# A change to a kernel

A Trainium2 kernel in raw Bass. Each change is traced through the code before it is run; then its result is given, and at the end why.

## The inputs

From the reference program:

~~~python
kernel_name = 'mk_prb_d1_jaxref_r8_989fe9'
_drawn_inputs = setup_inputs
def setup_inputs(seed: int=0):
    np.random.seed(seed)
    _w = jnp.asarray
    def _L0_attn_setup():
        import jax, jax.numpy as jnp
        import numpy as np
        H = 16
        TOPK_RATIO = 0.05
        LN_EPS = 1e-05
        def _layernorm(t, gamma, beta):
            mu = t.mean(-1, keepdims=True)
            var = t.var(-1, keepdims=True)
            return (t - mu) * jax.lax.rsqrt(var + LN_EPS) * gamma + beta
        key = jax.random.key(seed)
        ks = jax.random.split(key, 4)
        B, N, C = (2, 256, 128)
        x = jax.random.normal(ks[0], (B, N, C), dtype=jnp.float32)
        Wqkv = jax.random.normal(ks[1], (3 * C, C), dtype=jnp.float32) * (1.0 / np.sqrt(C))
        Wproj = jax.random.normal(ks[2], (C, C), dtype=jnp.float32) * (1.0 / np.sqrt(C))
        return {'x': x, 'Wqkv': Wqkv, 'bqkv': jnp.zeros((3 * C,), jnp.float32), 'q_gamma': jnp.ones((C // H,), jnp.float32), 'q_beta': jnp.zeros((C // H,), jnp.float32), 'k_gamma': jnp.ones((C // H,), jnp.float32), 'k_beta': jnp.zeros((C // H,), jnp.float32), 'alpha': jnp.full((H,), 0.5, jnp.float32), 'Wproj': Wproj, 'bproj': jnp.zeros((C,), jnp.float32)}
    _L0_attn_in = _L0_attn_setup()
    def _L0_ffn_setup():
        import jax, jax.numpy as jnp
        import numpy as np
        NUM_OPS, B, T, D = (8, 8, 64, 128)
        key = jax.random.key(seed)
        k1, k2, k3, k4 = jax.random.split(key, 4)
        x = jax.random.normal(k1, (B, T, D), dtype=jnp.float32)
        W = jax.random.normal(k2, (NUM_OPS, D, D), dtype=jnp.float32) * 0.02
        b = jnp.zeros((NUM_OPS, D), dtype=jnp.float32)
        logits = 0.001 * jax.random.normal(k3, (NUM_OPS,), dtype=jnp.float32)
        u = jax.random.uniform(k4, (NUM_OPS,), dtype=jnp.float32, minval=1e-06, maxval=1.0 - 1e-06)
        return {'x': x, 'W': W, 'b': b, 'logits': logits, 'u': u}
    _L0_ffn_in = _L0_ffn_setup()
    _d = {'L0_attn_x': _L0_attn_in['x'], 'L0_attn_Wqkv': _L0_attn_in['Wqkv'], 'L0_attn_bqkv': _L0_attn_in['bqkv'], 'L0_attn_q_gamma': _L0_attn_in['q_gamma'], 'L0_attn_q_beta': _L0_attn_in['q_beta'], 'L0_attn_k_gamma': _L0_attn_in['k_gamma'], 'L0_attn_k_beta': _L0_attn_in['k_beta'], 'L0_attn_alpha': _L0_attn_in['alpha'], 'L0_attn_Wproj': _L0_attn_in['Wproj'], 'L0_attn_bproj': _L0_attn_in['bproj'], 'L0_ffn_W': _L0_ffn_in['W'], 'L0_ffn_b': _L0_ffn_in['b'], 'L0_ffn_logits': _L0_ffn_in['logits'], 'L0_ffn_u': _L0_ffn_in['u']}
    _x0 = _d['L0_attn_x']
    _d['L0_attn_x'] = jax.random.normal(jax.random.fold_in(jax.random.key(seed), 1), (32, 256, 128), dtype=_x0.dtype)
    del _x0
    return _d
def setup_inputs(seed=0):
    import zlib
    import numpy as np
    out = dict(_drawn_inputs(seed))
    spreads = {'L0_attn_bqkv': (0.0, 0.1),
     'L0_attn_q_gamma': (1.0, 0.2),
     'L0_attn_q_beta': (0.0, 0.1),
     'L0_attn_k_gamma': (1.0, 0.2),
     'L0_attn_k_beta': (0.0, 0.8),
     'L0_attn_alpha': (0.5, 0.6),
     'L0_attn_bproj': (0.0, 0.1),
     'L0_ffn_b': (0.0, 0.1)}
    factors = {}
    for name, (base, spread) in spreads.items():
        noise = np.random.default_rng([zlib.crc32(name.encode()), seed]).standard_normal(out[name].shape)
        drawn = base * np.exp(spread * noise) if base else spread * noise
        out[name] = jnp.asarray(drawn.astype(out[name].dtype))
    for name, factor in factors.items():
        out[name] = (out[name] * factor).astype(out[name].dtype)
    return out
~~~

## The kernel

This version passes the check below. Parts that the changes do not touch are left out, as marked.

~~~python
from contextlib import ExitStack
import numpy as np
import concourse.bass as bass
from concourse import mybir
F32 = mybir.dt.float32
BF16 = mybir.dt.bfloat16
ALU = mybir.AluOpType
ACT = mybir.ActivationFunctionType
AX_X = mybir.AxisListType.X
P = 128
H = 16
D = 8
C = H * D
N = 256
NT = N // P
TOPK = max(1, int(N * 0.05))
LN_EPS = 1e-5
SUM_EPS = 1e-8
Z_EPS = 1e-6
SCORE_SCALE = float(1.0 / np.sqrt(np.float32(D)))
UNITS = H // 2
TILES = 4
QUADS = H // 4
VW = 32
VA = D + 1
REMOVED = -1.0
HUGE = float(2 ** 40)
PARTS = 3
SLOTS = [(0, 0), (0, 1), (0, 2), (1, 0), (1, 1), (1, 2), (2, 0), (2, 1)]
SLOTS_OF = ((slice(0, 3), slice(3, 6), slice(6, 8)), (slice(0, 8, 3), slice(1, 8, 3), slice(2, 8, 3)))
ROWS = len(SLOTS) * D
POOL_TILES = 3
RING = 8
FIRST = 2
X_STEPS = 5
QK_STEPS = 3
def wait(engine, semaphore, value):
    if isinstance(value, int) and value <= 0:
        return None
    return engine.wait_ge(semaphore, value)
def wait_alone(engine, semaphore, value, passed):
    w = wait(engine, semaphore, value)
    if w is not None:
        w.then_inc(passed, 1)
def build(nc, x, Wqkv, bqkv, q_gamma, q_beta, k_gamma, k_beta, alpha, Wproj, bproj, W, bW, logits, u, y):
    B = x.shape[0]
    OPS = W.shape[0]
# ... lines 48 to 51 left out
    scratch = nc.dram_tensor("part_slots", (2, H * ROWS, N), BF16, kind="Internal").ap()
    x_t = x.rearrange("b (t p) c -> b p t c", p=P)
    y_t = y.rearrange("b (t p) c -> b p t c", p=P)
    def exists(batch):
        return not isinstance(batch, int) or 0 <= batch < B
    with ExitStack() as ctx:
        def sb(name, shape, dt=F32):
            return ctx.enter_context(nc.sbuf_tensor(name, shape, dt))
        def ps(name, shape, dt=F32):
            return ctx.enter_context(nc.psum_tensor(name, shape, dt))
        def sem(name):
            return ctx.enter_context(nc.semaphore(name))
# ... lines 64 to 75 left out
        b_out = sb("b_out", [1, C])
        w_ops = sb("w_ops", [P, OPS, C])
        b_ops = sb("b_ops", [1, OPS, C])
        w_sel = sb("w_sel", [P, C])
        b_sel = sb("b_sel", [1, C])
        gate = sb("gate", [P, 12, OPS])
        gamma_in = sb("gamma_in", [P, 2, D])
        beta_in = sb("beta_in", [P, 2, D])
        gamma = sb("gamma", [P, 2, H, D])
        beta = sb("beta", [P, 2, H, D])
        mix = sb("mix", [P, 4, H])
        x_sb = sb("x_sb", [P, 2, NT, C])
        stats = sb("stats", [P, NT, 6])
        x_mv = sb("x_mv", [P, NT, 2])
        x_ln = sb("x_ln", [P, NT])
        x_shift = sb("x_shift", [P, 2, NT])
        x_rsqrt = sb("x_rsqrt", [P, 4, NT])
        xn = sb("xn", [P, NT, C])
        xnT = sb("xnT", [P, 2, N])
        qk_sq = sb("qk_sq", [P, NT * 2 * C])
        qk_raw = sb("qk_raw", [P, NT * 2 * C])
        qk_ss = sb("qk_ss", [P, NT * 2 * H])
        qk_ln = sb("qk_ln", [P, NT * 2 * H])
        qk_rsqrt = sb("qk_rsqrt", [P, 4, NT * 2 * H])
        qk_a = sb("qk_a", [P, NT * 2 * C])
        qk_b = sb("qk_b", [P, NT * 2 * C])
        qkn = sb("qkn", [P, NT * 2 * C])
        qkT = sb("qkT", [P, 2, N])
        residue = sb("residue", [P, 2, 2, N])
        part = sb("part", [P, PARTS, 2, N], BF16)
        q_slots = sb("q_slots", [P, 2, UNITS, N], BF16)
        k_slots = sb("k_slots", [P, 2, UNITS, N], BF16)
        d_max = sb("d_max", [P, NT * 2 * H])
        d_sub = sb("d_sub", [P, NT * 2 * C])
        q_exp = sb("q_exp", [P, 2, NT, C])
        k_exp = sb("k_exp", [P, NT, C])
        k_sum = sb("k_sum", [P, NT * H])
        k_rec = sb("k_rec", [P, NT * H])
        k_feat = sb("k_feat", [P, NT, C])
        v_aug = sb("v_aug", [P, 2, NT, H, VW])
        kv = sb("kv", [P, H, VA])
        qfT = sb("qfT", [P, N])
        lin_z = sb("lin_z", [P, 2, NT, H])
        lin = sb("lin", [P, 2, NT, C])
        ffn = sb("ffn", [P, NT, C])
        x_res = sb("x_res", [P, NT, C])
        base = sb("base", [P, 2, NT, C])
# ... lines 123 to 125 left out
        next8 = sb("next8", [P, RING, TILES, 8])
        rest = sb("rest", [P, TILES, N])
        e = sb("e", [P, RING, TILES, N])
        below = sb("below", [P, RING, TILES, N], BF16)
        kept = sb("kept", [P, 4, 2, NT, N])
        z = sb("z", [P, 2, NT, H])
        oT = sb("oT", [P, 2, QUADS, N])
        den = sb("den", [P, 3, NT, H])
        o_sparse = sb("o_sparse", [P, NT, C])
        o_sum = sb("o_sum", [P, NT, C])
        osT = sb("osT", [P, N])
        proj = sb("proj", [P, NT, C])
        out_sb = sb("out_sb", [P, NT, C])
        score_ps = ps("score_ps", [P, 2, 2, NT, N])
        turn_ps = ps("turn_ps", [P, 2, NT, N])
        pv_ps = ps("pv_ps", [P, 512])
        work_ps = ps("work_ps", [P, 512])
        names = """const_loaded w_loaded gate_loaded even_x_loaded odd_x_loaded res_loaded y_stored pool_const pool_step ident_ready setup_v setup_a setup_p gate_step
            scores_ready top_ready rest_ready next_ready drop_ready e8_ready waits_passed
            exp_done below_pool below_act turn_ready turn_copied pv_ready pv_copied
            x_stats x_mean x_rsqrt_step x_rsqrt_ready x_newton xn_ready
            w_xT xT_copied w_qk_ready sq_ready raw_ready ss_ready qk_rsqrt_step qk_rsqrt_ready qk_newton
            n_step qkn_ready w_qkT qkT_copied part_ready residue_ready slots_written first_loaded slots_loaded
            dmax_ready dsub_ready dexp_ready ksum_ready krec_ready feat_ready
            w_v_ready v_copied w_kv kv_ready w_qfT qfT_copied w_lin linz_step lin_ready
            w_ffn ffn_copied base_ready
            w_turn den_step osp_ready osum_ready w_osT osT_copied w_proj_ready proj_copied
            y_ready""".split()
        s = {n: sem(n) for n in names}
        x_loaded = (s["even_x_loaded"], s["odd_x_loaded"])
        block = ctx.enter_context(nc.Block())
        def iterations(engine, body):
            first, last = 2, B - 2
            for it in range(-2, first):
                body(it, it % 2)
            with engine.Fori(first, last - 1, 2) as i:
                body(i, 0)
                body(i + 1, 1)
            for it in range(last, B + 2):
                body(it, it % 2)
        assert B % 2 == 0 and B >= 6
        @block.sync
        def _(sp):
            sp.dma_start(x_sb[:, 0], x_t[0]).then_inc(x_loaded[0], 16)
            for i, src in enumerate((Wqkv[0:P], Wqkv[P:2 * P], Wqkv[2 * P:3 * P], Wproj)):
                sp.dma_start(w_in[:, i, :], src).then_inc(s["w_loaded"], 16)
            sp.dma_start(b_row[:, :], bqkv.rearrange("(o c) -> o c", o=1)).then_inc(s["const_loaded"], 16)
            sp.dma_start(b_out[:, :], bproj.rearrange("(o c) -> o c", o=1)).then_inc(s["gate_loaded"], 16)
# ... lines 174 to 182 left out
            def store(it):
                if exists(it - 2):
                    wait_alone(sp, s["y_ready"], it - 1, s["waits_passed"])
                    sp.dma_start(y_t[it - 2], out_sb[:]).then_inc(s["y_stored"], 16)
            def body(it, par):
                nxt = 1 - par
                if exists(it + 2) and not (isinstance(it, int) and it < 0):
                    wait_alone(sp, s["xn_ready"], NT * (it + 1), s["waits_passed"])
                    sp.dma_start(x_sb[:, par], x_t[it + 2]).then_inc(x_loaded[par], 16)
                if exists(it):
                    wait_alone(sp, s["base_ready"], it, s["waits_passed"])
                    sp.dma_start(x_res[:], x_t[it]).then_inc(s["res_loaded"], 16)
                if exists(it + 1):
                    wait_alone(sp, s["first_loaded"], 32 * (it + 1), s["waits_passed"])
                    wait_alone(sp, s["slots_loaded"], 32 * (it + 1), s["waits_passed"])
                    for p in range(PARTS):
                        wait_alone(sp, s["part_ready"], PARTS * (it + 1) + p + 1, s["waits_passed"])
                        for side in range(2):
                            slots = SLOTS_OF[side][p]
                            n = len(range(len(SLOTS))[slots])
                            dst = scratch[side].rearrange("(c s) n -> c s n", c=C)[:, slots]
                            sp.dma_start(dst, part[:, p, side, :].unsqueeze(1).to_broadcast([P, n, N])).then_inc(
                                s["slots_written"], 16)
                    wait_alone(sp, s["slots_written"], 16 * 2 * PARTS * (it + 2), s["waits_passed"])
# ... lines 207 to 213 left out
            iterations(sp, body)
            sp.wait_ge(s["y_stored"], 16 * B)
        @block.gpsimd
        def _(pool):
            def select(out, op, fill, base_, pattern, mult, n):
                pool.wait_ge(s["pool_step"], n)
                return nc.gpsimd.affine_select(out=out, in_=out, compare_op=op, fill=fill, base=base_,
                                               pattern=pattern, channel_multiplier=mult)
            nc.gpsimd.memset(ident[:], 0.0).then_inc(s["pool_step"], 1)
            select(ident[:], ALU.not_equal, 1.0, 0, [[-1, P]], 1, 1).then_inc(s["ident_ready"], 1)
            nc.gpsimd.memset(minus_huge[:], 0.0).then_inc(s["pool_step"], 1)
            nc.gpsimd.memset(own_head[:], 1.0).then_inc(s["pool_step"], 1)
            nc.gpsimd.memset(ones_row[:], 1.0).then_inc(s["pool_const"], 1)
            nc.gpsimd.memset(v_aug[:], 0.0).then_inc(s["pool_step"], 1)
            select(minus_huge[:], ALU.not_equal, -HUGE, 0, [[-1, P]], 1, 4).then_inc(s["pool_const"], 1)
            select(own_head[:], ALU.is_ge, 0.0, 0, [[-D, H], [0, VA]], 1, 4).then_inc(s["pool_step"], 1)
            select(own_head[:], ALU.is_ge, 0.0, D - 1, [[D, H], [0, VA]], -1, 5).then_inc(s["pool_const"], 1)
            for par in range(2):
                nc.gpsimd.memset(v_aug[:, par, :, :, D:VA], 1.0).then_inc(s["pool_const"], 1)
            nc.gpsimd.memset(top[:], 0.0).then_inc(s["pool_const"], 1)
            nc.gpsimd.memset(eps_row[:], 0.0).then_inc(s["pool_step"], 1)
            pool.wait_ge(s["pool_step"], 6)
            nc.gpsimd.memset(eps_row[:, :, D:VA], Z_EPS).then_inc(s["pool_const"], 1)
            gb = gamma[:].rearrange("p a h d -> p (a h d)")
            bb = beta[:].rearrange("p a h d -> p (a h d)")
            def halves(ap):
                return ap.rearrange("p (t f) -> p t f", t=NT)
            def heads(ap):
                return ap.rearrange("p (g d) -> p g d", d=D)
            def spread(ap):
                return ap.unsqueeze(2).to_broadcast([P, NT * 2 * H, D])
            def refine(rsqrt, kind, n):
                v, r, half, out = (rsqrt[:, i] for i in range(4))
                nc.gpsimd.tensor_tensor(half, half, v, ALU.mult).then_inc(s[kind + "_newton"], 1)
                wait_alone(pool, s[kind + "_newton"], n + 1, s["waits_passed"])
                nc.gpsimd.tensor_scalar(half, half, -1.0, 1.5, ALU.mult, ALU.add).then_inc(s[kind + "_newton"], 1)
                pool.wait_ge(s[kind + "_newton"], n + 2)
                nc.gpsimd.tensor_tensor(out, r, half, ALU.mult).then_inc(s[kind + "_newton"], 1)
            def normalise(it, n):
                if n == 0:
                    pool.wait_ge(s["raw_ready"], it + 2)
                    pool.wait_ge(s["qk_rsqrt_ready"], 2 * (it + 2))
                    refine(qk_rsqrt, "qk", QK_STEPS * (it + 1))
                    pool.wait_ge(s["qk_newton"], QK_STEPS * (it + 2))
                    nc.gpsimd.tensor_tensor(heads(qk_a[:]), heads(qk_raw[:]), spread(qk_rsqrt[:, 3]),
                                            ALU.mult).then_inc(s["n_step"], 1)
                else:
                    pool.wait_ge(s["n_step"], 2 * (it + 1) + n)
                    if isinstance(it, int) and it == -1:
                        pool.wait_ge(s["setup_v"], 5)
                    dst, src, other, op, done = (
                        (qk_b, qk_a, gb, ALU.mult, "n_step"), (qkn, qk_b, bb, ALU.add, "qkn_ready"))[n - 1]
                    nc.gpsimd.tensor_tensor(halves(dst[:]), halves(src[:]),
                                            other.unsqueeze(1).to_broadcast([P, NT, 2 * C]),
                                            op).then_inc(s[done], 1)
            def leave(it, p):
                pool.wait_ge(s["part_ready"], PARTS * (it + 1) + p + 1)
                if p == 0:
                    pool.wait_ge(s["qkT_copied"], it + 2)
                else:
                    pool.wait_ge(s["residue_ready"], 2 * (it + 1) + 1)
                src = qkT[:] if p == 0 else residue[:, 0]
                nc.gpsimd.tensor_tensor(residue[:, p], src, part[:, p], ALU.subtract).then_inc(s["residue_ready"], 1)
            def body(it, par):
                nxt = 1 - par
                for u_ in range(UNITS):
                    g = it * UNITS + u_
                    if u_ == 2 and exists(it + 1):
                        normalise(it, 1)
                    if u_ == 3 and exists(it + 1):
                        normalise(it, 2)
                    if u_ == 4 and exists(it + 1):
                        leave(it, 0)
                    if exists(it if u_ >= 2 else it - 1):
                        r = (u_ - 2) % RING
                        for t in range(POOL_TILES):
                            wait_alone(pool, s["next_ready"], TILES * (g - 2) + t + 1, s["waits_passed"])
                            nc.gpsimd.tensor_scalar(below[:, r, t, :], e[:, r, t, :],
                                                    next8[:, r, t, TOPK - 9:TOPK - 8], None,
                                                    ALU.is_lt).then_inc(s["below_pool"], 1)
                    if u_ == 1 and exists(it + 1):
                        normalise(it, 0)
                    if u_ == 0 and exists(it - 2):
                        pool.wait_ge(s["osp_ready"], NT * (it - 1))
                        pool.wait_ge(s["lin_ready"], it - 1)
                        nc.gpsimd.tensor_tensor(o_sum[:], o_sparse[:], lin[:, par],
                                                ALU.add).then_inc(s["osum_ready"], 1)
                    if u_ == 3 and exists(it - 2):
                        pool.wait_ge(s["proj_copied"], it - 1)
                        wait(pool, s["y_stored"], 16 * (it - 2))
                        nc.gpsimd.tensor_tensor(out_sb[:], proj[:], base[:, par], ALU.add).then_inc(s["y_ready"], 1)
                    if u_ == 3 and exists(it):
                        pool.wait_ge(s["ffn_copied"], it + 1)
                        pool.wait_ge(s["res_loaded"], 16 * (it + 1))
                        wait(pool, s["y_ready"], it - 1)
                        nc.gpsimd.tensor_tensor(base[:, par], ffn[:], x_res[:],
                                                ALU.add).then_inc(s["base_ready"], 1)
                    if u_ == 3 and exists(it + 1):
                        pool.wait_ge(s["dmax_ready"], it + 2)
                        nc.gpsimd.tensor_tensor(heads(d_sub[:]), heads(qkn[:]), spread(d_max[:]),
                                                ALU.subtract).then_inc(s["dsub_ready"], 1)
                    if u_ == 3 and exists(it + 2):
                        pool.wait_ge(s["x_rsqrt_ready"], 2 * (it + 3))
                        n = X_STEPS * (it + 2)
                        refine(x_rsqrt, "x", n)
                        pool.wait_ge(s["x_newton"], n + 3)
                        nc.gpsimd.tensor_tensor(x_shift[:, 0], x_mv[:, :, 0], x_rsqrt[:, 3],
                                                ALU.mult).then_inc(s["x_newton"], 1)
                        wait_alone(pool, s["x_newton"], n + 4, s["waits_passed"])
                        nc.gpsimd.tensor_scalar(x_shift[:, 1], x_shift[:, 0], -1.0, None,
                                                ALU.mult).then_inc(s["x_newton"], 1)
                    if u_ == 5 and exists(it + 1):
                        leave(it, 1)
                    if u_ == 7 and exists(it + 1):
                        pool.wait_ge(s["krec_ready"], it + 2)
                        pool.wait_ge(s["dexp_ready"], 2 * (it + 2))
                        nc.gpsimd.tensor_tensor(k_feat[:].rearrange("p t (h d) -> p (t h) d", d=D),
                                                k_exp[:].rearrange("p t (h d) -> p (t h) d", d=D),
                                                k_rec[:].unsqueeze(2).to_broadcast([P, NT * H, D]),
                                                ALU.mult).then_inc(s["feat_ready"], 1)
            iterations(pool, body)
        @block.vector
        def _(dve):
            step = [0]
            def setup(ins):
                step[0] += 1
                ins.then_inc(s["setup_p"], 1)
                dve.wait_ge(s["setup_p"], step[0])
            def stage_weights():
                dve.wait_ge(s["pool_const"], 7)
                dve.wait_ge(s["setup_a"], 1)
                wq4 = w_qk[:].rearrange("p (g d) -> p g d", d=D)
                setup(nc.vector.tensor_reduce(w_mean[:], wq4, AX_X, ALU.add))
                setup(nc.vector.tensor_scalar(w_mean[:], w_mean[:], 1.0 / D, None, ALU.mult))
                setup(nc.vector.tensor_tensor(wq4, wq4, w_mean[:].unsqueeze(2).to_broadcast([P, 2 * H, D]), ALU.subtract))
                dve.wait_ge(s["const_loaded"], 16 * 5)
                bq4 = b_row[:, 0:2 * C].rearrange("p (g d) -> p g d", d=D)
                setup(nc.vector.tensor_reduce(b_mean[:], bq4, AX_X, ALU.add))
                setup(nc.vector.tensor_scalar(b_mean[:], b_mean[:], 1.0 / D, None, ALU.mult))
                nc.vector.tensor_tensor(bq4, bq4, b_mean[:].unsqueeze(2).to_broadcast([1, 2 * H, D]),
                                        ALU.subtract).then_inc(s["setup_v"], 1)
                dve.wait_ge(s["setup_v"], 1)
                for i, factor in enumerate((SCORE_SCALE, 1.0)):
                    for dst, src in ((gamma, gamma_in), (beta, beta_in)):
                        nc.vector.tensor_scalar(dst[:, i], src[:, i].unsqueeze(1).to_broadcast([P, H, D]), factor, None,
                                                ALU.mult).then_inc(s["setup_v"], 1)
            def stage_gate():
                dve.wait_ge(s["gate_loaded"], 16 * 6)
                setup(nc.vector.reduce_max(gate[:, 2, 0:1], gate[:, 0, :], AX_X))
                nc.vector.tensor_scalar(gate[:, 3, :], gate[:, 0, :], gate[:, 2, 0:1], None,
# ... lines 364 to 366 left out
                setup(last)
                dve.wait_ge(s["setup_a"], 2)
                dve.wait_ge(s["setup_v"], 6)
                setup(nc.vector.tensor_scalar(gate[:, 3, :], gate[:, 3, :], gate[:, 5, 1:2], None, ALU.subtract))
                setup(nc.vector.tensor_tensor(gate[:, 3, :], gate[:, 3, :], gate[:, 6, :], ALU.subtract))
# ... lines 372 to 376 left out
                for dst, src, one in ((w_sel, w_ops, gate), (b_sel, b_ops, gate[0:1])):
                    setup(nc.vector.tensor_scalar(dst[:], src[:, 0, :], one[:, 8, 0:1], None, ALU.mult))
                    for i in range(1, OPS):
                        setup(nc.vector.scalar_tensor_tensor(out=dst[:], in0=src[:, i, :], scalar=one[:, 8, i:i + 1],
                                                             in1=dst[:], op0=ALU.mult, op1=ALU.add))
                nc.vector.tensor_tensor(b_out[:], b_out[:], b_sel[:], ALU.add).then_inc(s["setup_v"], 1)
                setup(nc.vector.tensor_scalar(mix[:, 1, :], mix[:, 1, :], 1.0, None, ALU.add))
                setup(nc.vector.reciprocal(mix[:, 2, :], mix[:, 1, :]))
                setup(nc.vector.tensor_scalar(mix[:, 3, :], mix[:, 2, :], -1.0, 1.0, ALU.mult, ALU.add))
            def alone(semaphore, value):
                wait_alone(dve, semaphore, value, s["waits_passed"])
            def body(it, par):
                nxt = 1 - par
                def largest(g, q, t):
                    alone(s["scores_ready"], g + 1)
                    nc.vector.max(top[:, q, t, 1:9], score_ps[:, q, t // 2, t % 2, :]).then_inc(s["top_ready"], 1)
                def remove(u_, t):
                    g1 = it * UNITS + u_ - 1
                    wait(dve, s["next_ready"], TILES * (g1 - 1) + t + 1)
                    alone(s["e8_ready"], g1 + 1)
                    nc.vector.match_replace(rest[:, t, :], e8[:, (u_ - 1) % 2, t, :], e[:, (u_ - 1) % RING, t, :],
                                            REMOVED).then_inc(s["rest_ready"], 1)
                def following(u_, t):
                    alone(s["rest_ready"], TILES * (it * UNITS + u_ - 1) + t + 1)
                    nc.vector.max(next8[:, (u_ - 1) % RING, t, :], rest[:, t, :]).then_inc(s["next_ready"], 1)
                def extra(u_, k):
                    if u_ == 0 and k == 1 and exists(it + 1):
                        dve.wait_ge(s["sq_ready"], it + 2)
                        nc.vector.tensor_reduce(qk_ss[:], qk_sq[:].rearrange("p (g d) -> p g d", d=D), AX_X,
                                                ALU.add).then_inc(s["ss_ready"], 1)
                    if u_ == 2 and k == 1 and exists(it):
                        dve.wait_ge(s["w_kv"], it + 1)
                        nc.vector.tensor_tensor(kv[:], work_ps[:, 0:H * VA].rearrange("p (h e) -> p h e", e=VA),
                                                own_head[:], ALU.mult).then_inc(s["kv_ready"], 1)
                    if u_ == 5 and 3 <= k <= 5 and exists(it):
                        w = work_ps[:, 0:NT * H * VA].rearrange("p (t h e) -> p t h e", t=NT, e=VA)
                        if k == 3:
                            dve.wait_ge(s["w_lin"], it + 1)
                            nc.vector.reciprocal(lin_z[:, 0], w[:, :, :, D]).then_inc(s["linz_step"], 1)
                        if k == 4:
                            dve.wait_ge(s["linz_step"], 2 * it + 1)
                            nc.vector.tensor_tensor(lin_z[:, 1], lin_z[:, 0],
                                                    mix[:, 3, :].unsqueeze(1).to_broadcast([P, NT, H]),
                                                    ALU.mult).then_inc(s["linz_step"], 1)
                        if k == 5:
                            dve.wait_ge(s["linz_step"], 2 * it + 2)
                            nc.vector.tensor_tensor(
                                lin[:, par].rearrange("p t (h d) -> p (t h) d", d=D),
                                work_ps[:, 0:NT * H * VA].rearrange("p (g e) -> p g e", e=VA)[:, :, 0:D],
                                lin_z[:, 1].rearrange("p t h -> p (t h)").unsqueeze(2).to_broadcast([P, NT * H, D]),
                                ALU.mult).then_inc(s["lin_ready"], 1)
                    if u_ == 3 and k == 5 and exists(it + 1):
                        dve.wait_ge(s["qkn_ready"], it + 2)
                        nc.vector.tensor_reduce(d_max[:], qkn[:].rearrange("p (g d) -> p g d", d=D), AX_X,
                                                ALU.max).then_inc(s["dmax_ready"], 1)
                    if u_ in (5, 7) and 1 <= k <= 4 and exists(it - 1):
# ... lines 433 to 435 left out
                        if k == 1:
                            dve.wait_ge(s["w_turn"], NT * (it - 1) + t + 1)
                            nc.vector.scalar_tensor_tensor(out=den[:, 0, t], in0=z[:, nxt, t], scalar=SUM_EPS,
                                                           in1=w[:, :, D], op0=ALU.mult,
                                                           op1=ALU.add).then_inc(s["den_step"], 1)
                        if k == 2:
                            dve.wait_ge(s["den_step"], n + 1)
                            nc.vector.reciprocal(den[:, 1, t], den[:, 0, t]).then_inc(s["den_step"], 1)
                        if k == 3:
                            dve.wait_ge(s["den_step"], n + 2)
                            nc.vector.tensor_tensor(den[:, 2, t], den[:, 1, t], mix[:, 2, :],
                                                    ALU.mult).then_inc(s["den_step"], 1)
                        if k == 4:
                            dve.wait_ge(s["den_step"], n + 3)
                            nc.vector.tensor_tensor(o_sparse[:, t].rearrange("p (h d) -> p h d", d=D), w[:, :, 0:D],
                                                    den[:, 2, t].unsqueeze(2).to_broadcast([P, H, D]),
                                                    ALU.mult).then_inc(s["osp_ready"], 1)
                    if u_ == 1 and exists(it + 2):
                        if k == 0:
                            dve.wait_ge(x_loaded[par], 16 + 8 * (it + 2 - par))
                            for t in range(NT):
                                nc.vector.bn_stats(stats[:, t], x_sb[:, par, t]).then_inc(s["x_stats"], 1)
                        if k == 5:
                            alone(s["x_stats"], NT * (it + 3))
                            for t in range(NT):
                                nc.vector.bn_aggr(x_mv[:, t], stats[:, t]).then_inc(s["x_mean"], 1)
                    if u_ == 5 and exists(it + 1):
                        if k == 5:
                            dve.wait_ge(s["dexp_ready"], 2 * (it + 2))
                            nc.vector.tensor_reduce(k_sum[:], k_exp[:].rearrange("p t (h d) -> p (t h) d", d=D), AX_X,
                                                    ALU.add).then_inc(s["ksum_ready"], 1)
                    if u_ == 6 and exists(it + 1) and k == 5:
                        dve.wait_ge(s["ksum_ready"], it + 2)
                        nc.vector.reciprocal(k_rec[:], k_sum[:]).then_inc(s["krec_ready"], 1)
                for u_ in range(UNITS):
                    if isinstance(it, int) and (it, u_) == (-2, 2):
                        stage_weights()
                    if isinstance(it, int) and (it, u_) == (-1, 4):
                        stage_gate()
                    g = it * UNITS + u_
                    q = u_ % 2
                    before = exists(it if u_ else it - 1)
                    if exists(it):
                        for t in range(TILES):
                            largest(g, q, t)
                    if before:
                        remove(u_, 0)
                    if exists(it):
                        dve.wait_ge(s["top_ready"], TILES * (g + 1))
                        nc.vector.tensor_tensor(drop[:, q], top[:, q], top[:, q, :, 1:2].to_broadcast(
                            [P, TILES, 9]), ALU.subtract).then_inc(s["drop_ready"], 1)
# ... lines 487 to 507 left out
        def _(act):
            nc.scalar.preload_act_table_set("natural_log_exp_and_others")
            act.wait_ge(s["w_xT"], 1)
            nc.scalar.copy(w_qk[:], work_ps[:, 0:2 * C]).then_inc(s["setup_a"], 1)
            nc.scalar.copy(w_v[:], work_ps[:, 2 * C:3 * C])
            nc.scalar.copy(w_proj[:], work_ps[:, 3 * C:4 * C]).then_inc(s["xT_copied"], 1)
            def stage_gate():
                act.wait_ge(s["setup_v"], 6)
                nc.scalar.activation(gate[:, 9, :], gate[:, 3, :], ACT.Exp,
                                     accum_out=gate[:, 5, 0:1]).then_inc(s["gate_step"], 1)
                nc.scalar.activation(gate[:, 10, :], gate[:, 1, :], ACT.Ln).then_inc(s["gate_step"], 1)
                nc.scalar.activation(mix[:, 1, :], mix[:, 0, :], ACT.Exp, scale=-1.0).then_inc(s["gate_step"], 1)
                act.wait_ge(s["gate_step"], 3)
                nc.scalar.activation(gate[:, 5, 1:2], gate[:, 5, 0:1], ACT.Ln)
                nc.scalar.activation(gate[:, 6, :], gate[:, 10, :], ACT.Ln, scale=-1.0).then_inc(s["setup_a"], 1)
            def rsqrt_steps(rsqrt, log, src, scale, kind, n):
                wait(act, s[kind + "_newton"], (X_STEPS if kind == "x" else QK_STEPS) * n)
                nc.scalar.activation(log, src, ACT.Ln, scale=scale, bias=LN_EPS).then_inc(s[kind + "_rsqrt_step"], 1)
                nc.scalar.activation(rsqrt[:, 0], src, ACT.Identity, scale=scale, bias=LN_EPS).then_inc(
                    s[kind + "_rsqrt_ready"], 1)
                act.wait_ge(s[kind + "_rsqrt_step"], 2 * n + 1)
                nc.scalar.activation(rsqrt[:, 1], log, ACT.Exp, scale=-0.5).then_inc(s[kind + "_rsqrt_step"], 1)
                act.wait_ge(s[kind + "_rsqrt_step"], 2 * n + 2)
                nc.scalar.activation(rsqrt[:, 2], rsqrt[:, 1], ACT.Square, scale=float(0.5 ** 0.5)).then_inc(
                    s[kind + "_rsqrt_ready"], 1)
            def body(it, par):
                nxt = 1 - par
                for u_ in range(UNITS):
# ... lines 536 to 538 left out
                    if exists(it if u_ >= 4 else it - 1):
                        wait(act, s["pv_ready"], it * QUADS + (u_ - 8) // 2 + 1)
                        for hh in range(2):
                            act.wait_ge(s["turn_ready"], 2 * (g - 4) + hh + 1)
# ... lines 543 to 552 left out
                    if exists(it):
                        act.wait_ge(s["drop_ready"], g + 1)
                        if u_ == 0:
                            wait(act, s["osp_ready"], NT * (it - 1))
                        wait(act, s["turn_ready"], 2 * (g - RING + 1))
                        for t in range(TILES):
                            nc.scalar.activation(e[:, u_ % RING, t, :], score_ps[:, u_ % 2, t // 2, t % 2, :], ACT.Exp,
# ... lines 560 to 569 left out
                    if u_ % 2 == 0 and exists(it if u_ >= 6 else it - 1):
                        act.wait_ge(s["pv_ready"], it * QUADS + (u_ - 6) // 2 + 1)
                        if u_ == 6:
                            wait(act, s["w_turn"], NT * (it - 1))
                        nc.scalar.copy(oT[:, par if u_ >= 6 else nxt, (u_ - 6) // 2 % 4], pv_ps[:, 0:N]).then_inc(
                            s["pv_copied"], 1)
                    if u_ == 0 and exists(it):
                        act.wait_ge(s["w_ffn"], it + 1)
                        wait(act, s["base_ready"], it)
                        nc.scalar.copy(ffn[:], work_ps[:, 0:NT * C].rearrange("p (t c) -> p t c", t=NT)).then_inc(
                            s["ffn_copied"], 1)
                    if u_ == 0 and exists(it + 1):
                        act.wait_ge(s["ss_ready"], it + 2)
                        rsqrt_steps(qk_rsqrt, qk_ln[:], qk_ss[:], 1.0 / D, "qk", it + 1)
                    if u_ == 3 and exists(it + 1):
                        act.wait_ge(s["w_qkT"], it + 2)
                        wait(act, s["residue_ready"], 2 * (it + 1))
                        nc.scalar.copy(qkT[:], work_ps[:].rearrange("p (a n) -> p a n", a=2)).then_inc(
                            s["qkT_copied"], 1)
                        wait(act, s["slots_written"], 16 * 2 * PARTS * (it + 1))
                        nc.scalar.copy(part[:, 0], work_ps[:].rearrange("p (a n) -> p a n", a=2)).then_inc(
                            s["part_ready"], 1)
# ... lines 592 to 604 left out
                    if u_ == 2 and exists(it - 2):
                        act.wait_ge(s["w_proj_ready"], it - 1)
                        wait(act, s["y_ready"], it - 2)
                        nc.scalar.copy(proj[:], work_ps[:, 0:NT * C].rearrange("p (t c) -> p t c", t=NT)).then_inc(
                            s["proj_copied"], 1)
                    if u_ == 2 and exists(it + 2):
                        act.wait_ge(s["x_mean"], NT * (it + 3))
                        rsqrt_steps(x_rsqrt, x_ln[:], x_mv[:, :, 1], 1.0, "x", it + 2)
                    if u_ == 5 and exists(it + 2):
                        act.wait_ge(s["x_newton"], X_STEPS * (it + 3))
                        wait(act, s["w_xT"], it + 3)
                        for t in range(NT):
                            nc.scalar.activation(xn[:, t], x_sb[:, par, t], ACT.Identity, scale=x_rsqrt[:, 3, t:t + 1],
                                                 bias=x_shift[:, 1, t:t + 1]).then_inc(s["xn_ready"], 1)
                    if u_ == 6 and exists(it + 2):
                        act.wait_ge(s["w_xT"], it + 4)
                        nc.scalar.copy(xnT[:, par], work_ps[:, 0:N]).then_inc(s["xT_copied"], 1)
                    if u_ == 7 and exists(it + 2):
                        act.wait_ge(s["w_qk_ready"], it + 3)
                        nc.scalar.activation(qk_sq[:], work_ps[:], ACT.Square).then_inc(s["sq_ready"], 1)
                        wait(act, s["n_step"], 2 * (it + 2))
                        nc.scalar.copy(qk_raw[:], work_ps[:]).then_inc(s["raw_ready"], 1)
            iterations(act, body)
        @block.tensor
        def _(pe):
# ... lines 630 to 632 left out
            for i in range(4):
                last = nc.tensor.transpose(work_ps[:, i * P:(i + 1) * P], w_in[:, i, :], ident[:])
            last.then_inc(s["w_xT"], 1)
            def body(it, par):
                nxt = 1 - par
                def scores(u_):
# ... lines 639 to 651 left out
                def turn(u_):
# ... lines 653 to 656 left out
                    for hh in range(2):
                        wait(pe, s["turn_copied"], 2 * (g2 - 1) + hh + 1)
                        for nt in range(NT):
                            t = 2 * hh + nt
# ... lines 661 to 666 left out
                def product(u_):
# ... lines 668 to 670 left out
                    pe.wait_ge(s["turn_copied"], 4 * (quad + 1))
                    wait(pe, s["pv_copied"], quad)
                    if u_ in (0, 6):
                        wait(pe, s["osp_ready"], NT * (it - 1) + (1 if u_ == 6 else 0))
                    for mc in range(NT):
                        for j in range(4):
# ... lines 677 to 681 left out
                def sums(u_):
                    t = (u_ - 5) // 2
                    pe.wait_ge(s["pv_copied"], QUADS * it + (t if exists(it) else 0))
                    if t:
                        pe.wait_ge(s["osp_ready"], NT * (it - 1) + t)
                    for q in range(QUADS):
                        last = nc.tensor.transpose(pv_ps[:, q * P:(q + 1) * P],
                                                   oT[:, nxt, q, t * P:(t + 1) * P], ident[:])
                    last.then_inc(s["w_turn"], 1)
# ... lines 691 to 793 left out
_NAMES = ["L0_attn_x", "L0_attn_Wqkv", "L0_attn_bqkv", "L0_attn_q_gamma", "L0_attn_q_beta", "L0_attn_k_gamma",
          "L0_attn_k_beta", "L0_attn_alpha", "L0_attn_Wproj", "L0_attn_bproj", "L0_ffn_W", "L0_ffn_b",
          "L0_ffn_logits", "L0_ffn_u"]
def kernel(**inputs):
# ... lines 798 to 801 left out
    for name in _NAMES:
        a = np.ascontiguousarray(inputs[name])
        arrays[f"in_{name}"] = a
        args.append(nc.dram_tensor(f"in_{name}", a.shape, mybir.dt.from_np(a.dtype), kind="ExternalInput").ap())
    shape = arrays["in_L0_attn_x"].shape
    args.append(nc.dram_tensor("out_y", shape, F32, kind="ExternalOutput").ap())
# ... lines 808 to 811 left out
~~~

## The check

Each version is built for the chip and then run in the instruction-level simulator with its race detector on. The run must end, and the outputs must be finite and agree with the reference within bounds. A version can fail by a data race, a semaphore race, a deadlock, NaN or inf, wrong values, a read of memory that it has not written, or a refusal by the build. The simulator fills memory that was never written with NaN and refuses most reads of bytes that still belong to an earlier tile.

## Change 1, to the kernel above

~~~diff
--- before.py
+++ after.py
@@ -94,6 +94,8 @@
         xnT = sb("xnT", [P, 2, N])
         qk_sq = sb("qk_sq", [P, NT * 2 * C])
         qk_raw = sb("qk_raw", [P, NT * 2 * C])
+        sq_half = sb("sq_half", [P, NT * 2 * H, 4])
+        sq_quarter = sb("sq_quarter", [P, NT * 2 * H, 2])
         qk_ss = sb("qk_ss", [P, NT * 2 * H])
         qk_ln = sb("qk_ln", [P, NT * 2 * H])
         qk_rsqrt = sb("qk_rsqrt", [P, 4, NT * 2 * H])
@@ -144,7 +146,7 @@
             scores_ready top_ready rest_ready next_ready drop_ready e8_ready waits_passed
             exp_done below_pool below_act turn_ready turn_copied pv_ready pv_copied
             x_stats x_mean x_rsqrt_step x_rsqrt_ready x_newton xn_ready
-            w_xT xT_copied w_qk_ready sq_ready raw_ready ss_ready qk_rsqrt_step qk_rsqrt_ready qk_newton
+            w_xT xT_copied w_qk_ready sq_ready sq_step raw_ready ss_ready qk_rsqrt_step qk_rsqrt_ready qk_newton
             n_step qkn_ready w_qkT qkT_copied part_ready residue_ready slots_written first_loaded slots_loaded
             dmax_ready dsub_ready dexp_ready ksum_ready krec_ready feat_ready
             w_v_ready v_copied w_kv kv_ready w_qfT qfT_copied w_lin linz_step lin_ready
@@ -278,6 +280,16 @@
                 nxt = 1 - par
                 for u_ in range(UNITS):
                     g = it * UNITS + u_
+                    if u_ == 0 and exists(it + 1):
+                        pool.wait_ge(s["sq_ready"], it + 2)
+                        src = qk_sq[:].rearrange("p (g d) -> p g d", d=D)
+                        for i, (dst, w) in enumerate(((sq_half[:], 4), (sq_quarter[:], 2),
+                                                      (qk_ss[:].unsqueeze(2), 1))):
+                            if i:
+                                pool.wait_ge(s["sq_step"], 2 * (it + 1) + i)
+                            nc.gpsimd.tensor_tensor(dst, src[:, :, 0:w], src[:, :, w:2 * w], ALU.add).then_inc(
+                                s["sq_step" if i < 2 else "ss_ready"], 1)
+                            src = dst
                     if u_ == 2 and exists(it + 1):
                         normalise(it, 1)
                     if u_ == 3 and exists(it + 1):
@@ -298,21 +310,11 @@
                         pool.wait_ge(s["lin_ready"], it - 1)
                         nc.gpsimd.tensor_tensor(o_sum[:], o_sparse[:], lin[:, par],
                                                 ALU.add).then_inc(s["osum_ready"], 1)
-                    if u_ == 3 and exists(it - 2):
-                        pool.wait_ge(s["proj_copied"], it - 1)
-                        wait(pool, s["y_stored"], 16 * (it - 2))
-                        nc.gpsimd.tensor_tensor(out_sb[:], proj[:], base[:, par], ALU.add).then_inc(s["y_ready"], 1)
-                    if u_ == 3 and exists(it):
-                        pool.wait_ge(s["ffn_copied"], it + 1)
-                        pool.wait_ge(s["res_loaded"], 16 * (it + 1))
-                        wait(pool, s["y_ready"], it - 1)
-                        nc.gpsimd.tensor_tensor(base[:, par], ffn[:], x_res[:],
-                                                ALU.add).then_inc(s["base_ready"], 1)
                     if u_ == 3 and exists(it + 1):
                         pool.wait_ge(s["dmax_ready"], it + 2)
                         nc.gpsimd.tensor_tensor(heads(d_sub[:]), heads(qkn[:]), spread(d_max[:]),
                                                 ALU.subtract).then_inc(s["dsub_ready"], 1)
-                    if u_ == 3 and exists(it + 2):
+                    if u_ == 4 and exists(it + 2):
                         pool.wait_ge(s["x_rsqrt_ready"], 2 * (it + 3))
                         n = X_STEPS * (it + 2)
                         refine(x_rsqrt, "x", n)
@@ -324,6 +326,16 @@
                                                 ALU.mult).then_inc(s["x_newton"], 1)
                     if u_ == 5 and exists(it + 1):
                         leave(it, 1)
+                    if u_ == 6 and exists(it - 2):
+                        pool.wait_ge(s["proj_copied"], it - 1)
+                        wait(pool, s["y_stored"], 16 * (it - 2))
+                        nc.gpsimd.tensor_tensor(out_sb[:], proj[:], base[:, par], ALU.add).then_inc(s["y_ready"], 1)
+                    if u_ == 6 and exists(it):
+                        pool.wait_ge(s["ffn_copied"], it + 1)
+                        pool.wait_ge(s["res_loaded"], 16 * (it + 1))
+                        wait(pool, s["y_ready"], it - 1)
+                        nc.gpsimd.tensor_tensor(base[:, par], ffn[:], x_res[:],
+                                                ALU.add).then_inc(s["base_ready"], 1)
                     if u_ == 7 and exists(it + 1):
                         pool.wait_ge(s["krec_ready"], it + 2)
                         pool.wait_ge(s["dexp_ready"], 2 * (it + 2))
@@ -400,10 +412,6 @@
                     alone(s["rest_ready"], TILES * (it * UNITS + u_ - 1) + t + 1)
                     nc.vector.max(next8[:, (u_ - 1) % RING, t, :], rest[:, t, :]).then_inc(s["next_ready"], 1)
                 def extra(u_, k):
-                    if u_ == 0 and k == 1 and exists(it + 1):
-                        dve.wait_ge(s["sq_ready"], it + 2)
-                        nc.vector.tensor_reduce(qk_ss[:], qk_sq[:].rearrange("p (g d) -> p g d", d=D), AX_X,
-                                                ALU.add).then_inc(s["ss_ready"], 1)
                     if u_ == 2 and k == 1 and exists(it):
                         dve.wait_ge(s["w_kv"], it + 1)
                         nc.vector.tensor_tensor(kv[:], work_ps[:, 0:H * VA].rearrange("p (h e) -> p h e", e=VA),
@@ -457,6 +465,7 @@
                                 nc.vector.bn_stats(stats[:, t], x_sb[:, par, t]).then_inc(s["x_stats"], 1)
                         if k == 5:
                             alone(s["x_stats"], NT * (it + 3))
+                            alone(s["x_newton"], X_STEPS * (it + 2))
                             for t in range(NT):
                                 nc.vector.bn_aggr(x_mv[:, t], stats[:, t]).then_inc(s["x_mean"], 1)
                     if u_ == 5 and exists(it + 1):
~~~

### Trace

1. The diff, hunk by hunk.
- New SBUF tensors `sq_half` [128, 64, 4] and `sq_quarter` [128, 64, 2], F32.
- A new semaphore `sq_step`.
- Pool, `u_ == 0`: three adds, qk_sq → sq_half → sq_quarter → qk_ss, incrementing sq_step twice and ss_ready once.
- Pool: the `out_sb` and `base` adds leave `u_ == 3`; the x refine and x_shift move from `u_ == 3` to `u_ == 4`.
- Pool: the `out_sb` and `base` adds reappear at `u_ == 6`, after `leave(it, 1)`'s place.
- DVE `extra`: the tensor_reduce into qk_ss goes, and its wait on sq_ready goes with it.
- DVE, `u_ == 1`, k == 5: `alone(s["x_newton"], X_STEPS * (it + 2))` is added before bn_aggr.

2. Space and operands. Growth is 1024 + 512 = 1536 bytes per partition. The large printed tensors (e 32 KiB, below and kept 16 KiB each, v_aug, q_slots, k_slots, oT 8 KiB each) leave ample room, so no sum is needed. Pool adds F32 SBUF operands only, which is legal; PSUM is not touched. Shapes: src [P,64,8] gives halves 0:4 and 4:8 into [P,64,4]; then 0:2 and 2:4 into [P,64,2]; then 0:1 and 1:2 into `qk_ss[:].unsqueeze(2)` = [P,64,1]. The third sum covers all eight squares. Only the order of addition differs from the reduce.

3. Are the sq_step values right? First trip it = -1: waits are 2*0+1 = 1 and 2*0+2 = 2, and the adds bring it to 1, then 2. At it = 0 the waits are 3 and 4. Last trip it = B-2: 2B-1 and 2B. Two increments a trip, one engine, each read waits on its own producer. The Trainium skill warns that consecutive Pool instructions are no barrier between cores; here every dependent add waits on a completion semaphore.

4. First read of qk_sq. At it = -1 Pool waits `sq_ready, it + 2` = 1. ACT's Square at (-2, u7) makes it 1, for batch 0. Good.

5. Overwrites. Can ACT rewrite qk_sq at (it, u7) while Pool's first add reads it? ACT at (it, u0) runs `act.wait_ge(s["ss_ready"], it + 2)`, and ss_ready comes from the third add, issued only after sq_step proved the first two complete. That closes qk_sq. For sq_half and sq_quarter, Pool's next trip waits sq_ready it+3, whose Square follows that same ACT wait, so all three earlier adds are complete.
For qk_ss, ACT reads it in Ln and Identity. Pool's `normalise(it, 0)` at u1 waits `qk_rsqrt_ready, 2 * (it + 2)`, which covers Identity and Square, and ACT issued Exp after waiting for Ln. Both reads are over before Pool's write at it+1.

6. Does Pool's earlier wait form a cycle? Pool at (it, u0) now stops for ACT (it-1, u7). Before, its first wait on that work was raw_ready in normalise at u1, after the below operations for units 6 and 7 of it-1. ACT at (it-1, u7) waits turn_ready for unit 3 (`2 * (g - 4) + hh + 1`), n_step from Pool u2 of it-1, and w_qk_ready. Pool has by then done units up to 5 at its u7. Unit 3's below is done at u5. PE's body is partly left out; ACT's printed waits need no turn beyond unit 3. ACT at (it, u0) then waits ss_ready, which Pool gives without needing ACT u0. No cycle shows.

7. The x refine at u4. It waits x_rsqrt_ready 2*(it+3), produced by ACT at u2. ACT needs x_newton 5*(it+3) at u5. Pool before that needs `leave(it, 0)`, hence ACT u3, and next_ready of unit 2, which DVE reaches at its u3. No step waits for ACT u5, so this advances.

8. base and out_sb at u6. ACT (it+1, u0) waits `base_ready, it + 1`; Pool gives it at (it, u6), needing ffn_copied from ACT (it, u0) and res_loaded from SP's x_res, issued early in SP's body. ACT (it+1, u2) waits y_ready it-1, given at (it, u6). SP's store comes after the printed part writes; its exact place is left out, but Pool u6 needs only part_ready and residue work, not SP's slot loads. The base overwrite of the same par waits `y_ready, it - 1`, just incremented by the add that read it.
At the tail, it = B+1 reads base of batch B-1, written at (B-1, u6). The o_sum at (B, u0) is later on Pool, and the proj_copied wait follows from it through PE and ACT, so the order stands. For the last store, y_ready reaches B at (B+1, u6), which meets SP.

9. bn_aggr and the lost DVE wait. The removed sq_ready wait had ordered DVE behind ACT (it-1, u7). x_mv is read by Pool at (it-1, u4) and by ACT at (it-1, u2). The added wait is x_newton 5*(it+2): at it = -2 it is 0 and skipped; at it = -1 it is 5, the count after batch 0; at it = 0, 10. Pool's fourth increment is the reader of x_mv, and Pool had waited for ACT's Identity first; ACT's Ln was waited for before Exp. Closed. DVE at (it, u1) waits only on Pool of the previous trip, so no cycle arises.

10. Does `stats` lose an order too? bn_stats at (it, u1, k 0) overwrites what bn_aggr read a trip earlier, before the new wait. For it ≥ 0, `largest` waits scores_ready, which follows through ACT's part copy (it-1, u3) from ACT's x_mean wait at u2. For it = -1 no such wait exists, but `stage_weights` at (-2, u2) comes after bn_aggr on DVE, and `setup` waits for the completion of later DVE instructions. The first of them cannot finish ahead of bn_aggr, as the Trainium skill gives VectorE a strict FIFO queue whose next operation starts after the pipe drains. Closed.

11. Other users of DVE's old wait: kv waits w_kv, d_max waits qkn_ready, lin waits w_lin, k_sum waits dexp_ready. Each keeps its own. ss_ready has one producer, now Pool, once a trip, so ACT's count it+2 holds.

12. Weighing. No certain fault appears. The riskiest new access is bn_aggr's overwrite of x_mv, closed by `alone(s["x_newton"], X_STEPS * (it + 2))`; next is the rewrite of qk_sq, closed by ACT's ss_ready wait. Residual risk lies in the unprinted PE and SP order. The forecast is a pass.

Verdict before the run: it passes the check (chance of passing: 88 in 100).

### Result

The version passed the check.

## Why change 1 passed

A near version failed with a data race:

~~~text
RaceCondition: Single-core race (core 0)
WRITE(x_mv) without proper synchronization with prior op READ(x_mv) which is Activation instruction #5, but this WRITE is only synchronized with Activation instructions through #1.
Prior Instruction I-3183 : ACT Activation out=[dt.float32@x_rsqrt_set:[[8, 128], [1, 2]]] in=[dt.float32@x_mv_set+1:[[4, 128], [2, 2]], 0.00001, 1, 0] func=ActivationFunctionType.Identity  update:S[x_rsqrt_ready]++1
Current Instruction I-1157 : DVE BNStatsAggregate out=[dt.float32@x_mv_set:[[4, 128], [1, 2]]] in=[dt.float32@stats_set:[[12, 128], [1, 6]]]  update:S[x_mean]++1
~~~

From that version to this one:

~~~diff
--- before.py
+++ after.py
@@ -466,4 +466,5 @@
                         if k == 5:
                             alone(s["x_stats"], NT * (it + 3))
+                            alone(s["x_newton"], X_STEPS * (it + 2))
                             for t in range(NT):
                                 nc.vector.bn_aggr(x_mv[:, t], stats[:, t]).then_inc(s["x_mean"], 1)
~~~

The weak place is `x_mv`, rewritten by `bn_aggr` once a trip. In the earlier kernel DVE's `dve.wait_ge(s["sq_ready"], it + 2)` at `u_ == 0` protected it. That count comes from ACT's Square at (it-1, u7), behind ACT's `act.wait_ge(s["x_newton"], X_STEPS * (it + 3))` at (it-1, u5), which has the value `X_STEPS * (it + 2)` in trip-it terms. The change moves the reduction to Pool, and DVE loses that wait.

The near version lacks only `alone(s["x_newton"], X_STEPS * (it + 2))`. Its message names ACT's Identity reading `x_mv` as the unordered prior op, against BNStatsAggregate. ACT instruction #5 is likely the Identity at it = -2 (three weight copies, Ln, Identity), and the write is likely the one at it = -1, where DVE knew ACT only through `setup_a`.

With the line, DVE waits for 5 at it = -1. Pool adds those five only after `x_rsqrt_ready` 2, so Identity is complete; Ln completed before Exp; Pool's own `x_mv` read is the fourth increment. The rule, from the message: a write needs a synchronised path from every earlier reader on another engine. The near version's outcome on a chip: not run.

The trace in hindsight. Step 9 decided it, with the right wait and counts. Step 8 errs: "The o_sum at (B, u0)" with proj_copied following from it. Pool's o_sum serves batch it-2, so batch B-1's is at (B+1, u0); the order still stands, as that is later on Pool. Its "Pool u6 needs only part_ready and residue work" is too narrow: the `out_sb` add there also waits `proj_copied` and `y_stored`, the latter raised by SP's store of the trip before. Step 10 overstates "starts after the pipe drains": the Trainium skill's VectorE page says a next operation that is not held starts earlier. Its chain for it ≥ 0, and steps 6 and 8, rest partly on left-out PE and SP lines. The pass settles, for the simulator, the doubts over cycles and over `stats`.

To carry over. When a change moves an instruction to another engine, list what its removed wait also ordered for later writes on the old engine, and check that each overwritten buffer's readers on other engines are still waited for.
